# A change to a kernel

A Trainium2 kernel in raw Bass. Each change is traced through the code before it is run; then its result is given, and at the end why.

## The inputs

From the reference program:

~~~python
kernel_name = 'mk_adaln_d1_jaxref_r8_dee7d3'
~~~

The reference program's inputs, by name, type and shape:

~~~text
L0_attn_hidden_states: float32 [16, 256, 256]
L0_attn_wq_a: float32 [192, 256]
L0_attn_q_norm_w: float32 [192]
L0_attn_wq_b: float32 [3072, 192]
L0_attn_wkv_a: float32 [128, 256]
L0_attn_kv_norm_w: float32 [64]
L0_attn_wkv_b: float32 [4096, 64]
L0_attn_wo: float32 [256, 2048]
L0_ffn_router_weight: float32 [256]
L0_ffn_router_bias: float32 [1]
L0_ffn_w1: float32 [256, 1024]
L0_ffn_b1: float32 [1024]
L0_ffn_w2: float32 [1024, 256]
L0_ffn_b2: float32 [256]
L0_c: float32 [16, 256]
L0_wmod: float32 [256, 1536]
~~~

## The kernel

This version passes the check below. Parts that the changes do not touch are left out, as marked.

~~~python
from contextlib import ExitStack
import numpy as np
import concourse.bass as bass
from concourse import mybir
F32 = mybir.dt.float32
F32R = mybir.dt.float32r
ACT = mybir.ActivationFunctionType
ALU = mybir.AluOpType
P = 128
B, S, D = 16, 256, 256
NH, QL, KL, DR, DN, DV = 16, 192, 64, 64, 128, 128
DFF = 1024
NT = S // P
KD = D // P
NP = NH // 2
NG = NP // 4
# ... lines 17 to 19 left out
NF = DFF // P
# ... lines 21 to 28 left out
def adaln_layer(nc, x, q_norm_w, router_w, router_b, w1, b1, w2, b2, wmod, c_cols, wa_cols, wqn_rows, wqp_cols, wkv_rows,
                wo_cols, kw_both, ident_in, mask_in, rope_rows, rope_tokens, out):
    mod_rows = nc.dram_tensor("mod_rows", (B, 4 * D), F32, kind="Internal").ap()
    with ExitStack() as ctx:
# ... lines 33 to 36 left out
        banks = ctx.enter_context(nc.psum_tensor("bank", [P, 8, 512], F32))
        bank = [banks[:, i, :] for i in range(8)]
        x_sb = sb("x_sb", [P, B * NT * D])
        ident = sb("ident", [P, P])
# ... lines 41 to 56 left out
        act_hi = sb("act_hi", [P, NF * S], F32R, t_ctx)
        act_lo = sb("act_lo", [P, NF * S], F32R, t_ctx)
# ... lines 59 to 62 left out
        act_full = sb("act_full", [P, NF * S])
# ... lines 64 to 82 left out
        mod_g = sb("mod_g", [P, 2, D])
        h2 = sb("h2", [P, 2, NT * D])
        h2_n = sb("h2_n", [P, NT * D])
# ... lines 86 to 155 left out
        f_sum = sb("f_sum", [P, NT * D])
        f_mix = sb("f_mix", [P, NT * D])
        f_gate = sb("f_gate", [P, NT * D])
        f_out = sb("f_out", [P, 2, NT * D])
        f_wg = sb("f_wg", [P, NT * D])
        f_bw = sb("f_bw", [P, NT * D])
        f_rest = sb("f_rest", [P, NT * D])
# ... lines 163 to 212 left out
        a_qgen = sem("a_qgen")
        a_rot = sem("a_rot")
        a_latq = sem("a_latq")
# ... lines 216 to 231 left out
        ld_ffn = [sem("ld_w1"), sem("ld_w2")]
        ld_ffn_small = sem("ld_ffn_small")
        ld_modh = [sem("ld_modh_even"), sem("ld_modh_odd")]
        ld_modg = [sem("ld_modg_even"), sem("ld_modg_odd")]
# ... lines 236 to 242 left out
        f_h2 = sem("f_h2")
        f_rout = sem("f_rout")
        f_tanh = sem("f_tanh")
        f_summed = sem("f_summed")
        f_ht = sem("f_ht")
# ... lines 248 to 250 left out
        f_act = sem("f_act")
        f_lo = sem("f_lo")
        f_down = sem("f_down")
        f_mixed = sem("f_mixed")
        f_half = sem("f_half")
        f_own = sem("f_own")
        f_weight = sem("f_weight")
        f_bias = sem("f_bias")
        f_scaled_last = sem("f_scaled_last")
        f_gated = sem("f_gated")
        f_done = sem("f_done")
        stored = [sem("stored_even"), sem("stored_odd")]
# ... lines 263 to 279 left out
        def last_batches(b, n):
            return isinstance(b, int) and b + n >= B
        block = ctx.enter_context(nc.Block())
        @block.sync
        def _(sp):
# ... lines 285 to 292 left out
            sp.dma_start(ident[:, :], ident_in).then_inc(ld_ident, 16)
# ... lines 294 to 318 left out
            def load_g(b, slot):
                sp.dma_start(mod_g[:, slot, :], mod_rows[bass.ds(b, 1), 3 * D:4 * D].broadcast_to([P, D])).then_inc(ld_modg[slot], 16)
# ... lines 321 to 329 left out
            sp.dma_start(w1_nat.rearrange("p (k n) -> p k n", k=KD), w1.rearrange("(k p) n -> p k n", p=P)).then_inc(ld_ffn[0], 16)
            sp.dma_start(w2_nat.rearrange("p (k n) -> p k n", k=NF), w2.rearrange("(k p) n -> p k n", p=P)).then_inc(ld_ffn[1], 16)
            def next_h(b, slot):
                sp.wait_ge(f_h2, b + 1)
                load_h(b + 2, slot)
            def next_g(b, slot):
                sp.wait_ge(f_gated, b + 1)
                load_g(b + 2, slot)
            def store(b, slot):
                sp.wait_ge(f_done, b + 1)
# ... lines 340 to 352 left out
            for t in range(NT):
                sp.wait_ge(f_done, B + t)
# ... lines 355 to 358 left out
        def _(pe):
# ... lines 360 to 374 left out
            def turn_x(n):
# ... lines 376 to 380 left out
                for k in range(KD):
                    for t in range(NT):
                        last = nc.tensor.transpose(bank[0][:, k * S + t * P:k * S + t * P + P],
                                                   xhat[:, n % 2, t * D + k * P:t * D + k * P + P], ident[:, :])
                last.then_inc(p_ht, 1)
            def project_x(n, t):
# ... lines 387 to 391 left out
                for k in range(KD):
                    c0 = k * S + t * P
                    last = mm(bank[2 + 2 * (n % 2) + t][:, 0:WA], h_t[:, n % 2, c0:c0 + P], wa_t[:, k * WA:k * WA + WA],
                              start=(k == 0), stop=(k == KD - 1))
                last.then_inc(p_proj, 1)
            def turn_q(n):
# ... lines 398 to 403 left out
                for t in range(NT):
                    nc.tensor.transpose(to[:, t * P:t * P + P], qn[:, n % 2, t * P:t * P + P], ident[:, :])
                nc.tensor.transpose(to[:, S:S + P], qn[:, n % 2, S:NT * QL], ident[:, :]).then_inc(p_tq, 1)
            def turn_k(n):
# ... lines 408 to 410 left out
                for t in range(NT):
                    last = nc.tensor.transpose(bank[6][:, t * P:t * P + P], keys[:, n % 2, t, :], ident[:, :])
# ... lines 413 to 444 left out
            def modulation(n):
# ... lines 446 to 450 left out
                for k in range(KD):
                    last = mm(bank[7][0:B, :], silu_t[:, k * B:k * B + B], wmod_late[:, k, n * 512:n * 512 + 512],
                              start=(k == 0), stop=(k == KD - 1))
                last.then_inc(s_mod, 1)
            def queries(b, p):
                if p == 0:
                    pe.wait_ge(q_hi_done, 2 * (b + 1))
                if later(b, 1) or p >= 1:
                    pe.wait_ge(a_latq, NP * b + p)
                else:
                    pe.wait_ge(p_hsb, B)
                w = [slice(p * 256 + tile * P, p * 256 + tile * P + P) for tile in range(2)]
# ... lines 463 to 472 left out
                last.then_inc(a_qgen, 1)
            def scores(b, p, first=False):
# ... lines 475 to 478 left out
                for j in range(2):
                    if not first:
# ... lines 481 to 486 left out
            def turn_probs(b, p):
                u = NP * b + p
                pe.wait_ge(a_norm, u + 1)
                for j in range(2):
                    if later(b, 1) or p >= 1:
                        pe.wait_ge(a_pt[j], u)
                    for n in range(3):
                        last = nc.tensor.transpose(bank[3 + j][:, n * P:n * P + P], probs[:, p % 2, j, n * P:n * P + P], ident[:, :])
                    last.then_inc(a_ptr, 1)
            def weigh(b, g):
                n2 = NG * b + g
# ... lines 498 to 511 left out
            def project(b, g, half, pairs):
                n2 = NG * b + g
                pe.wait_ge(a_olo, 2 * n2 + half + 1)
                if g == 0 and half == 0:
                    if later(b, 1):
                        pe.wait_ge(a_gated, b)
                    else:
                        pe.wait_ge(p_kq, B)
                for i in pairs:
                    w = slice((4 * g + 2 * half + i) * D, (4 * g + 2 * half + i) * D + D)
                    for t in range(NT):
                        last = three(bank[7][:, t * D:t * D + D], (o_hi[:, i * S + t * P:i * S + t * P + P], o_lo[:, i * S + t * P:i * S + t * P + P]),
                                     (wout_hi[:, w], wout_lo[:, w]), g == 0 and half == 0 and i == 0 and t == 0,
                                     g == NG - 1 and half == 1 and i == 1, skip_group_check=True)
                if 1 in pairs:
                    last.then_inc(a_out, 1)
            def before(b, p, lag):
# ... lines 529 to 534 stand in the diff
                    if first and p == 0:
                        turn_q(B - 1)
                        turn_k(B - 1)
                    if not first or p >= 2:
                        turn_probs(*before(b, p, 2))
                    if p + 2 < NP:
                        queries(b, p + 2)
                    elif not last:
# ... lines 543 to 548 stand in the diff
                        project(*group(b, p, 7), 1, (0,))
                    if p % 4 == 0 and not first:
                        project(*group(b, p, 8), 1, (1,))
            def turn_h(b, slot):
# ... lines 553 to 559 stand in the diff
                for j in range(2):
                    f = 2 * g + j
                    for k in range(KD):
                        w = slice(k * DFF + f * P, k * DFF + f * P + P)
                        last = three(bank[g][:, j * S:j * S + S], (w1_hi[:, w], w1_lo[:, w]),
                                     (h2_hi[:, k * S:k * S + S], h2_lo[:, k * S:k * S + S]), k == 0, k == KD - 1)
# ... lines 566 to 591 left out
                    turn_k(b - 1)
            turn_q(B - 2)
            turn_k(B - 2)
            attention(0, first=True)
# ... lines 596 to 604 stand in the diff
            weigh(B - 1, NG - 1)
            up_first(2)
            project(B - 1, NG - 1, 0, (0, 1))
            up_first(3)
            project(B - 1, NG - 1, 1, (0, 1))
            leave(pe, "tensor")
            def down(b, slot, first=False):
                if not first:
                    pe.wait_ge(f_summed, b)
                for g in range(NF // 2):
                    if first:
                        pe.wait_ge(f_w, NF // 2 + g + 1)
                    pe.wait_ge(f_lo, (NF // 2) * b + g + 1)
                    for f in (2 * g, 2 * g + 1):
                        for t in range(NT):
                            a = slice(f * S + t * P, f * S + t * P + P)
                            done = three(bank[4 + t][:, 0:D], (act_hi[:, a], act_lo[:, a]),
                                         (w2_hi[:, f * D:f * D + D], w2_lo[:, f * D:f * D + D]), f == 0, f == NF - 1)
                    if g == 1:
                        turn_h(b + 1, 1 - slot)
                done.then_inc(f_down, 1)
            def up(b):
                pe.wait_ge(f_hsplit, b + 1)
                for g in range(NF // 2):
                    pe.wait_ge(f_act, (b - 1) * (NF // 2) + g + 1)
                    up_part(b, g)
            def down_last():
                b = B - 1
                pe.wait_ge(f_summed, b)
# ... lines 634 to 640 stand in the diff
                    done.then_inc(f_half, 1)
            down(0, 0, first=True)
            with pe.Fori(0, (B - 2) // 2) as i:
                for slot in range(2):
# ... lines 645 to 649 left out
        def _(dve):
# ... lines 651 to 666 left out
            v.tensor_tensor(silu_t[:, :], c_t[:, :], sig_t[:, :], ALU.mult).then_inc(silu_done, 1)
            def statistics(i, part=0, parts=1):
# ... lines 669 to 671 left out
                for n in range(n0 + part * size, n0 + part * size + size):
                    last = v.bn_stats(bn_raw[:, n, :], x_sb[:, n * D:n * D + D])
# ... lines 674 to 676 left out
            def moments(i):
                c = slice(*GROUPS[i])
                even, odd = bn_raw[:, c, 0:3], bn_raw[:, c, 3:6]
                v.tensor_tensor(tok_mean[:, c], even[:, :, 1], odd[:, :, 1], ALU.add)
                v.tensor_tensor(tok_gap[:, c], even[:, :, 1], odd[:, :, 1], ALU.subtract)
                link(v.tensor_tensor(tok_m2[:, c], even[:, :, 2], odd[:, :, 2], ALU.add))
                link(v.scalar_tensor_tensor(out=tok_gap2[:, c], in0=tok_gap[:, c], scalar=0.25, in1=tok_gap[:, c],
                                            op0=ALU.mult, op1=ALU.mult))
                link(v.scalar_tensor_tensor(out=tok_shift[:, c], in0=tok_m2[:, c], scalar=1.0 / D, in1=tok_gap2[:, c],
                                            op0=ALU.mult, op1=ALU.add))
                v.tensor_scalar_add(tok_var[:, c], tok_shift[:, c], LN_EPS).then_inc(var_done, 1)
            def shift(i):
                c = slice(*GROUPS[i])
                dve.wait_ge(rstd_done, i + 1)
                link(v.scalar_tensor_tensor(out=tok_shift[:, c], in0=tok_mean[:, c], scalar=-0.5, in1=tok_rstd[:, c],
                                            op0=ALU.mult, op1=ALU.mult))
            def normed(n):
                if n >= 2:
                    dve.wait_ge(p_ht, n - 1)
                for t in range(NT):
                    g = n * NT + t
                    last = v.tensor_scalar(xhat[:, n % 2, t * D:t * D + D], x_sb[:, g * D:g * D + D],
                                           tok_rstd[:, g:g + 1], tok_shift[:, g:g + 1], ALU.mult, ALU.add)
                last.then_inc(p_xhat, 1)
            def rows(n):
# ... lines 702 to 710 left out
                for c0, n0, n1 in ((0, 0, P), (S, P, QL)):
                    v.tensor_tensor(qn[:, s, c0:c0 + NT * (n1 - n0)].rearrange("p (t c) -> p t c", t=NT), src[:, :, n0:n1],
                                    r[:, :, 0:1].broadcast_to([P, NT, n1 - n0]), ALU.mult)
                v.tensor_tensor(keys[:, s, :, 0:KL], src[:, :, QL:QL + KL], r[:, :, 1:2].broadcast_to([P, NT, KL]), ALU.mult)
                v.tensor_tensor(kr_cos[:, s, :, :], src[:, :, r0:r2], rope_tok[:, :, 0:DR], ALU.mult)
                v.tensor_tensor(kr_sin[:, s, :, 0:DR // 2], src[:, :, r1:r2], rope_tok[:, :, DR:DR + DR // 2], ALU.mult)
                v.tensor_tensor(kr_sin[:, s, :, DR // 2:DR], src[:, :, r0:r1], rope_tok[:, :, DR + DR // 2:2 * DR],
                                ALU.mult).then_inc(p_rows, 1)
# ... lines 719 to 723 left out
            def absorb(b):
                kind, m = fold(b)
                src = bank[7]
                if kind == 0:
                    dve.wait_ge(s_wq_hi, m + 1)
                    v.scalar_tensor_tensor(out=lat_part(wq_lo0[:, :], m), in0=src[:, 0:S].rearrange("p (n c) -> p n c", n=2), scalar=qw[:, 0:1],
                                           in1=lat_part(wq_hi0[:, :].bitcast(F32), m), op0=ALU.mult, op1=ALU.subtract)
                    v.scalar_tensor_tensor(out=lat_part(wq_hl1[KW1:P, :], m), in0=src[0:KW1, S:2 * S].rearrange("p (n c) -> p n c", n=2),
                                           scalar=qw[0:KW1, 1:2], in1=lat_part(wq_hl1[0:KW1, :].bitcast(F32), m),
                                           op0=ALU.mult, op1=ALU.subtract).then_inc(s_wq_lo, 1)
                if kind == 1:
                    dve.wait_ge(s_wout_hi, m + 1)
                    w = slice(2 * m * D, 2 * m * D + 2 * D)
                    v.scalar_tensor_tensor(out=wout_lo[:, w], in0=src[:, :], scalar=kw_col[:, 0:1], in1=wout_hi[:, w].bitcast(F32),
                                           op0=ALU.mult, op1=ALU.subtract).then_inc(s_wout_free, 1)
            def pe_low(i):
# ... lines 740 to 743 left out
                v.scalar_tensor_tensor(out=pe_part(lo, g), in0=nat[:, g * NP // 2:(g + 1) * NP // 2, :], scalar=w,
                                       in1=pe_part(hi.bitcast(F32), g), op0=ALU.mult, op1=ALU.subtract).then_inc(pe_lo_done, 1)
# ... lines 746 to 748 left out
            def split_q(b, part):
                dve.wait_ge(q_hi_done, 2 * b + part + 1)
                if part == 0:
                    last = v.tensor_tensor(q_lo0[:, :], qn_t0[:, bass.ds(b * S, S)], q_hi0[:, :].bitcast(F32), ALU.subtract)
                else:
                    for t in range(NT):
                        row, col = slice(t * KW1, t * KW1 + KW1), slice(t * P, t * P + P)
                        last = v.tensor_tensor(q_lo1[0:KW1, col], qn_t1[row, bass.ds(b * P, P)], q_hi1[row, col].bitcast(F32), ALU.subtract)
                last.then_inc(q_split, 1)
            def masked(b, p):
                u = NP * b + p
                if not isinstance(b, int) or u >= 2:
                    dve.wait_ge(a_exp, 2 * (u - 1))
                for j in range(2):
# ... lines 763 to 765 left out
                    v.tensor_tensor_reduce(out=o[:, 0:P], in0=s[:, 0:P], in1=mask_pad[:, P:2 * P], scale=-SCALE, scalar=3.0e38,
                                           op0=ALU.add, op1=ALU.min, accum_out=m[:, 2 * j:2 * j + 1])
                    v.tensor_tensor_reduce(out=o[:, P:SCORE], in0=s[:, P:SCORE], in1=mask_pad[:, :], scale=-SCALE, scalar=3.0e38,
                                           op0=ALU.add, op1=ALU.min, accum_out=m[:, 2 * j + 1:2 * j + 2]).then_inc(a_masked, 1)
            def rotate(b, p):
                u = NP * b + p
                dve.wait_ge(a_qgen, u + 1)
                if not isinstance(b, int) or u >= 2:
                    dve.wait_ge(a_query, u - 1)
                src = bank[0][:, S:2 * S]
                v.tensor_tensor(pe_cos[:, p % 2, :], src, rope[:, 0:S], ALU.mult)
                v.stream_shuffle(pe_rot[:, p % 2, :], src, SWAP16).then_inc(a_rot, 1)
            def keep_pt(b, p):
                u = NP * b + p
                dve.wait_ge(a_ptr, 2 * u + 1)
                if not isinstance(b, int) or u >= 4:
                    dve.wait_ge(a_pv, NG * b + p // 4)
                v.tensor_copy(pt[:, p % 4, 0, :], bank[3][:, 0:SCORE]).then_inc(a_pt[0], 1)
            def invert(b, p):
                u = NP * b + p
                dve.wait_ge(a_exp, 2 * (u + 1))
                if not isinstance(b, int) or u >= 2:
                    dve.wait_ge(a_norm, u - 1)
                v.reciprocal(row_inv[:, p % 2, :], row_sum[:, p % 2, :]).then_inc(a_inv, 1)
            def split_o(b, g, half):
                dve.wait_ge(a_ohi, 2 * (NG * b + g) + half + 1)
                v.tensor_tensor(o_lo[:, :], bank[5 + half][:, :], o_hi[:, :].bitcast(F32), ALU.subtract).then_inc(a_olo, 1)
            def gate(b, t):
                if t == 0:
                    dve.wait_ge(a_out, 2 * NG * (b + 1))
                    dve.wait_ge(gate_loaded, 16 * (b + 1))
                    dve.wait_ge(gated_free, b + 1)
                last = v.tensor_tensor(gated[:, t * D:t * D + D], bank[7][:, t * D:t * D + D], gate_a[:, :], ALU.mult)
                if t == NT - 1:
                    last.then_inc(a_gated, 1)
            def before(b, p, lag):
                return (b, p - lag) if p >= lag else (b - 1, p - lag + NP)
            def group(b, p, lag):
# ... lines 804 to 817 stand in the diff
                    if p + 2 < NP:
                        rotate(b, p + 2)
                    elif not last:
                        rotate(b + 1, p + 2 - NP)
                    if last and p == 0:
                        variance(0)
                    if last and p == 2:
# ... lines 825 to 834 stand in the diff
                        split_q(b + 1, 0)
                        split_q(b + 1, 1)
            def chain(b, n, ins):
                ins.then_inc(vec_step, 1)
                dve.wait_ge(vec_step, 2 * b + base + n)
            def variance(b):
                if isinstance(b, int) and b == B - 1:
                    dve.wait_ge(gated_free, B + 1)
                for t in range(NT):
                    last = v.bn_stats(f_bn[:, t, :], x_sb[:, bass.ds((b * NT + t) * D, D)])
# ... lines 845 to 850 left out
            def normed2(b, first=False):
                dve.wait_ge(f_rstd_done, b + 1)
                v.scalar_tensor_tensor(out=f_shift[:, :], in0=f_stat[:, :, 0], scalar=-1.0, in1=f_rstd[:, :],
                                       op0=ALU.mult, op1=ALU.mult).then_inc(f_shifted, 1)
                if not first:
                    dve.wait_ge(f_scaled, b)
                dve.wait_ge(f_shifted, b + 1)
                for t in range(NT):
                    last = v.tensor_scalar(h2_n[:, t * D:t * D + D], x_sb[:, bass.ds((b * NT + t) * D, D)],
                                           f_rstd[:, t:t + 1], f_shift[:, t:t + 1], ALU.mult, ALU.add)
                last.then_inc(f_xhat, 1)
            def low_w(n):
                dve.wait_ge(f_hi_w, n + 1)
                g = n % (NF // 2)
                if n < NF // 2:
                    v.tensor_tensor(w1_part(w1_lo[:, :], g), w1_part(w1_nat, g), w1_part(w1_hi[:, :].bitcast(F32), g),
                                    ALU.subtract).then_inc(f_w, 1)
                else:
                    v.tensor_tensor(w2_part(w2_lo[:, :], g), w2_part(w2_nat, g), w2_part(w2_hi[:, :].bitcast(F32), g),
                                    ALU.subtract).then_inc(f_w, 1)
# ... lines 871 to 876 stand in the diff
                v.tensor_tensor(act_lo[:, a], act_full[:, a], act_hi[:, a].bitcast(F32), ALU.subtract).then_inc(f_lo, 1)
            statistics(0)
            shift(0)
            normed(0)
# ... lines 881 to 921 left out
                rows(b)
            keep_k(B - 2)
            base = step[0]
            attention(0, first=True)
# ... lines 926 to 937 stand in the diff
                split_o(B - 1, NG - 1, half)
            leave(dve, "vector")
            def score(b, slot):
                dve.wait_ge(f_h2, b + 1)
                if not isinstance(b, int) or b >= 2:
                    dve.wait_ge(f_tanh, b - 1)
                carry_wait()
                for t in range(NT):
                    last = v.tensor_tensor_reduce(out=rout_junk[:, t, :], in0=h2[:, slot, t * D:t * D + D], in1=rw_row[:, :],
                                                  scale=1.0, scalar=0.0, op0=ALU.mult, op1=ALU.add,
                                                  accum_out=rout[:, slot, t:t + 1])
                last.then_inc(f_rout, 1)
            def mix(b, slot):
                dve.wait_ge(f_down, b + 1)
                if not isinstance(b, int) or b >= 1:
                    dve.wait_ge(f_gated, b)
                for t in range(NT):
                    v.tensor_tensor(f_sum[:, t * D:t * D + D], bank[4 + t][:, 0:D], b2_row[:, :], ALU.add)
                dve.wait_ge(f_tanh, b + 1)
                last = v.tensor_scalar(rout_w[:, slot, :], rout_t[:, slot, :], 1.0, 0.5, ALU.add, ALU.mult)
                last.then_inc(f_summed, 1)
                dve.wait_ge(f_summed, b + 1)
                for t in range(NT):
                    last = v.scalar_tensor_tensor(out=f_mix[:, t * D:t * D + D], in0=f_sum[:, t * D:t * D + D],
                                                  scalar=rout_w[:, slot, t:t + 1], in1=h2[:, slot, t * D:t * D + D],
                                                  op0=ALU.mult, op1=ALU.add)
                last.then_inc(f_mixed, 1)
            def finish_last():
                dve.wait_ge(f_tanh, B)
                v.tensor_scalar(rout_w[:, 1, :], rout_t[:, 1, :], 1.0, 0.5, ALU.add, ALU.mult).then_inc(f_summed, 1)
                dve.wait_ge(f_summed, B)
                dve.wait_ge(ld_modg[1], 16 * (B // 2))
                for t in range(NT):
                    last = v.tensor_scalar(f_wg[:, t * D:t * D + D], mod_g[:, 1, :], rout_w[:, 1, t:t + 1], None, ALU.mult)
                last.then_inc(f_weight, 1)
                dve.wait_ge(f_weight, 1)
                wide = b2_row[:, :].rearrange("p (a d) -> p a d", a=1).broadcast_to([P, NT, D])
# ... lines 975 to 982 stand in the diff
                    col = slice(t * D, t * D + D)
                    dve.wait_ge(f_half, t + 1)
                    v.tensor_tensor(f_mix[:, col], bank[4 + t][:, 0:D], f_wg[:, col], ALU.mult).then_inc(f_scaled_last, 1)
                    dve.wait_ge(f_scaled_last, t + 1)
                    v.tensor_tensor(f_out[:, 1, col], f_mix[:, col], f_rest[:, col], ALU.add).then_inc(f_done, 1)
            def products(b):
                split_act(b, 0)
                if not last_batches(b, 2):
# ... lines 991 to 997 stand in the diff
                    normed2(b + 2)
# ... lines 999 to 1004 stand in the diff
            products(0)
            for t in range(NT):
                gate(B - 1, t)
            enter(dve, "vector", 1)
            dve.wait_ge(ld_ffn_small, 16 * 4)
# ... lines 1010 to 1016 stand in the diff
                feed(2 * i + 1, 1)
            feed(B - 4, 0)
            feed(B - 3, 1)
# ... lines 1020 to 1023 left out
        def _(act):
# ... lines 1025 to 1027 left out
            act.dma_start(x_sb[:, n0 * D:n1 * D].rearrange("p (n d) -> p n d", d=D),
# ... lines 1029 to 1037 left out
            def modulated(n):
# ... lines 1039 to 1043 left out
                for k in range(KD):
# ... lines 1045 to 1081 left out
            def round_q(b, part):
                src = bass.ds(b * S, S)
                if isinstance(b, int) and b == 0:
                    act.wait_ge(p_kq, 1)
                if part == 0:
                    if not isinstance(b, int) or b >= 1:
                        act.wait_ge(a_qgen, NP * b)
# ... lines 1089 to 1094 left out
            def swap_key(b, half):
                if half == 0 and (not isinstance(b, int) or b >= 2):
                    act.wait_ge(a_score, 2 * NP * (b - 1))
                if isinstance(b, int) and b == 0:
                    act.wait_ge(p_kk, 1)
                own, other = slice(half * 64, half * 64 + 64), slice(64 - half * 64, P - half * 64)
                a(key_sw[own, bass.ds((b % 2) * S, S)], key_t[other, bass.ds(b * S, S)], ACT.Copy).then_inc(k_swapped, 1)
            def latent_rows(b, p):
                u = NP * b + p
                act.wait_ge(a_rot, u + 1)
                if not isinstance(b, int) or u >= 2:
# ... lines 1106 to 1108 left out
                a(query[64:128, p % 2, S:2 * S], src[64:128, 0:S], ACT.Copy).then_inc(a_latq, 1)
            def exps(b, p, j):
                u = NP * b + p
                if j == 0 and (not isinstance(b, int) or u >= 2):
# ... lines 1113 to 1115 left out
                for t, c in enumerate((slice(0, P), slice(P, SCORE))):
# ... lines 1117 to 1120 left out
            def keep_pt(b, p):
                u = NP * b + p
                act.wait_ge(a_ptr, 2 * u + 2)
                if not isinstance(b, int) or u >= 4:
                    act.wait_ge(a_pv, NG * b + p // 4)
                a(pt[:, p % 4, 1, :], bank[4][:, 0:SCORE], ACT.Copy).then_inc(a_pt[1], 1)
            def keep_latent(b):
                if not isinstance(b, int) or b >= 1:
                    act.wait_ge(a_pv, NG * b)
# ... lines 1130 to 1133 left out
            def round_o(b, g, half):
                n2 = NG * b + g
                act.wait_ge(a_pv, n2 + 1)
                if not isinstance(b, int) or n2 >= 1 or half:
                    act.wait_ge(a_out, 2 * n2 + half)
                a(o_hi[:, :], bank[5 + half][:, :], ACT.Copy).then_inc(a_ohi, 1)
            def before(b, p, lag):
                return (b, p - lag) if p >= lag else (b - 1, p - lag + NP)
            def group(b, p, lag):
                return (b, (p - lag) // 4) if p >= lag else (b - 1, (p - lag + NP) // 4)
            def attention(b, first=False, last=False):
                for p in range(NP):
                    if p + 1 < NP:
# ... lines 1147 to 1156 stand in the diff
                        keep_q(B - 1)
                    exps(b, p, 0)
                    if p in (0, 4) and not last:
                        swap_key(b + 1, p // 4)
                    if p == 5 and not last:
# ... lines 1162 to 1172 stand in the diff
                    act.wait_ge(f_up, (NF // 2) * b)
                a(h2_hi[:, :], bank[0 if first else 6][:, :], ACT.Copy).then_inc(f_hhi, 1)
            def high_w(n):
                g = n % (NF // 2)
                if n < NF // 2:
                    a(w1_part(w1_hi[:, :], g), w1_part(w1_nat, g), ACT.Copy).then_inc(f_hi_w, 1)
                else:
                    a(w2_part(w2_hi[:, :], g), w2_part(w2_nat, g), ACT.Copy).then_inc(f_hi_w, 1)
# ... lines 1181 to 1200 left out
                    swap_key(0, b - 7)
            keep_q(B - 2)
            keep_latent(0)
            attention(0, first=True)
# ... lines 1205 to 1212 stand in the diff
                high_w(4 + n)
            round_o(B - 1, NG - 1, 0)
            a(warm[:, :], half_neg[:, 0:1], ACT.Gelu_apprx_tanh)
            round_o(B - 1, NG - 1, 1)
            leave(act, "scalar")
            def gelus(b, first=False):
                if first:
                    act.wait_ge(f_w, NF // 2)
                else:
                    act.wait_ge(f_down, b)
                for g in range(NF // 2):
# ... lines 1224 to 1229 stand in the diff
            def router(b, slot):
                act.wait_ge(f_rout, b + 1)
                if not isinstance(b, int) or b >= 2:
                    act.wait_ge(f_mixed, b - 1)
                a(rout_t[:, slot, :], rout[:, slot, :], ACT.Tanh, bias=rb_col[:, 1:2], scale=0.5).then_inc(f_tanh, 1)
            gelus(0, True)
# ... lines 1236 to 1243 stand in the diff
                    router(2 * i + 2 + slot, slot)
            gelus(B - 1)
        @block.gpsimd
        def _(pool):
# ... lines 1248 to 1256 left out
            def token_rstd(i):
                c = slice(*GROUPS[i])
                pool.wait_ge(var_done, i + 1)
                g.tensor_tensor(tok_rstd[:, c], tok_var[:, c], half_neg[:, c], ALU.pow).then_inc(rstd_done, 1)
            def scale_kv(n):
# ... lines 1262 to 1265 left out
                g.tensor_tensor(part, part, kw_row[:, :].rearrange("p (a c) -> p a c", a=1).broadcast_to([P, 4, KL]),
                                ALU.mult).then_inc(kv_scaled, 1)
            def rms(n):
                s = n % 2
                pool.wait_ge(p_sq, 2 * n + 2)
                link(g.tensor_tensor(rms_var[:, s, :], sumsq[:, s, :], rms_eps[:, :], ALU.add))
# ... lines 1272 to 1274 left out
            def finish_keys(n):
# ... lines 1276 to 1278 left out
                for t in range(NT):
# ... lines 1280 to 1282 left out
                    last = g.tensor_tensor(dst, runs(kr_cos[:, s, t, :]), runs(kr_sin[:, s, t, :]), ALU.add)
                last.then_inc(p_norm, 1)
            def limited_gates(part):
# ... lines 1286 to 1295 left out
                if part == 2:
                    link(g.tensor_tensor(up, up, side, ALU.mult))
                if part == 3:
                    link(g.tensor_scalar(side, raw[:, 0::3, :], 0.0, None, ALU.is_lt))
                if part == 4:
                    link(g.tensor_tensor(down, down, side, ALU.mult))
                if part == 5:
                    link(g.tensor_tensor(lim[:, 0::3, :], up, down, ALU.add))
                if part == 6:
                    g.tensor_scalar(lim[:, 1, :], raw[:, 2, :], 1.0, None, ALU.add)
                    g.tensor_copy(lim[:, 2, :], raw[:, 1, :]).then_inc(mod_out_done, 1)
            base_u = B + 1 + 7
            def finish_rope(b, p):
                u = NP * b + p
                pool.wait_ge(a_rot, u + 1)
                g.tensor_tensor(pe_rot[:, p % 2, :], pe_rot[:, p % 2, :], rope[:, S:2 * S], ALU.mult).then_inc(pool_step, 1)
                done = 2 * u + base_u - (1 if isinstance(b, int) and u == 0 else 0)
                pool.wait_ge(pool_step, done + 1)
                pool.wait_ge(a_latq, u + 1)
                g.tensor_tensor(query[0:64, p % 2, S:2 * S], pe_rot[0:64, p % 2, :], pe_cos[0:64, p % 2, :], ALU.add).then_inc(pool_step, 1)
                pool.wait_ge(pool_step, done + 2)
                g.tensor_tensor(query[64:128, p % 2, 0:S], pe_rot[64:128, p % 2, :], pe_cos[64:128, p % 2, :], ALU.add).then_inc(a_query, 1)
                pool.wait_ge(a_query, u + 1)
            def normalise(b, p):
# ... lines 1320 to 1322 left out
                for t, (c0, n) in enumerate(((0, P), (P, S))):
                    part = probs[:, p % 2, :, c0:c0 + n]
                    last = g.tensor_tensor(part, part, inv[:, :, t:t + 1].broadcast_to([P, 2, n]), ALU.mult)
                last.then_inc(a_norm, 1)
            def rstd(b):
                pool.wait_ge(f_var_done, b + 1)
                g.tensor_tensor(f_rstd[:, :], f_var[:, :], half_neg[:, 0:NT], ALU.pow).then_inc(f_rstd_done, 1)
            def scale_rows(b, slot, nth):
                pool.wait_ge(ld_modh[slot], 16 * nth)
                pool.wait_ge(f_xhat, b + 1)
                for t in range(NT):
                    last = g.tensor_tensor(h2_m[:, t * D:t * D + D], h2_n[:, t * D:t * D + D], mod_h[:, slot, 0:D], ALU.mult)
                last.then_inc(f_scaled, 1)
            def shift_rows(b, slot):
                pool.wait_ge(f_scaled, b + 1)
                if not isinstance(b, int) or b >= 2:
                    pool.wait_ge(f_mixed, b - 1)
                for t in range(NT):
                    last = g.tensor_tensor(h2[:, slot, t * D:t * D + D], h2_m[:, t * D:t * D + D], mod_h[:, slot, D:2 * D], ALU.add)
                last.then_inc(f_h2, 1)
                pool.wait_ge(f_h2, b + 1)
            def add_out(b):
                pool.wait_ge(a_gated, b + 1)
                rows = x_sb[:, bass.ds(b * NT * D, NT * D)]
                g.tensor_tensor(rows, rows, gated[:, :], ALU.add).then_inc(gated_free, 1)
                pool.wait_ge(gated_free, b + 2)
            def attention(b, first=False, last=False):
                for p in range(NP):
                    if p + 1 < NP:
                        finish_rope(b, p + 1)
                    elif not last:
# ... lines 1354 to 1360 stand in the diff
                    if last and p == 2:
# ... lines 1362 to 1369 stand in the diff
            rms(0)
            for b in range(B):
                if b == B - 2:
                    pool.wait_ge(ld_rope, 32)
# ... lines 1374 to 1385 left out
                if b in (4, 5, 6, 8, 9, 10, 11):
                    limited_gates((4, 5, 6, 8, 9, 10, 11).index(b))
            attention(0, first=True)
            with pool.Fori(1, B - 1) as b:
# ... lines 1390 to 1395 stand in the diff
                pool.wait_ge(ld_modg[slot], 16 * (before + 1))
                if not isinstance(before, int) or before:
                    pool.wait_ge(stored[slot], 16 * before)
                for t in range(NT):
                    last = g.tensor_tensor(f_gate[:, t * D:t * D + D], f_mix[:, t * D:t * D + D], mod_g[:, slot, :], ALU.mult)
                last.then_inc(f_gated, 1)
                pool.wait_ge(f_gated, b + 1)
                g.tensor_tensor(f_out[:, slot, :], f_gate[:, :], x_sb[:, bass.ds(b * NT * D, NT * D)], ALU.add).then_inc(f_done, 1)
                pool.wait_ge(f_done, b + 1)
            def ahead(b, slot, nth):
                rstd(b)
                scale_rows(b, slot, nth)
            def two_steps(i):
# ... lines 1409 to 1413 left out
                if not isinstance(i, int) or i < B // 2 - 2:
# ... lines 1415 to 1417 left out
            ahead(2, 0, 2)
            add_out(B - 1)
            enter(pool, "gpsimd", 1)
            two_steps(0)
# ... lines 1422 to 1436 stand in the diff
    rows = [DN + half * 32 + g * 16 + j for half, g in RUNS for j in range(16)]
    heads = wq_b.reshape(NH, DN + DR, QL)
    return {"c_cols": c.reshape(B, KD, P).transpose(2, 1, 0).reshape(P, KD * B),
            "wa_cols": np.concatenate([wq_a, wkv_a]).reshape(WA, KD, P).transpose(2, 1, 0).reshape(P, KD * WA),
# ... lines 1441 to 1445 left out
def shape_constants():
# ... lines 1447 to 1455 left out
    return {"ident": np.eye(P, dtype=f), "mask": masks, "rope_rows": rows.astype(f), "rope_tokens": tokens.astype(f)}
def kernel(**inputs):
# ... lines 1458 to 1462 left out
    given["L0_ffn_b1"] = given["L0_ffn_b1"].reshape(NF, P).T
# ... lines 1464 to 1472 left out
~~~

## The check

Each version is built for the chip and then run in the instruction-level simulator with its race detector on. The run must end, and the outputs must be finite and agree with the reference within bounds. A version can fail by a data race, a semaphore race, a deadlock, NaN or inf, wrong values, a read of memory that it has not written, or a refusal by the build. The simulator fills memory that was never written with NaN and refuses most reads of bytes that still belong to an earlier tile.

## Change 1, to the kernel above

~~~diff
--- before.py
+++ after.py
@@ -529,6 +529,14 @@
                 return (b, p - lag) if p >= lag else (b - 1, p - lag + NP)
             def group(b, p, lag):
                 return (b, (p - lag) // 4) if p >= lag else (b - 1, (p - lag + NP) // 4)
+            def turn_first():
+                pe.wait_ge(f_h2, 1)
+                pe.wait_ge(a_latq, NP * B)
+                for k in range(KD):
+                    for t in range(NT):
+                        last = nc.tensor.transpose(bank[0][:, k * S + t * P:k * S + t * P + P],
+                                                   h2[:, 0, t * D + k * P:t * D + k * P + P], ident[:, :])
+                last.then_inc(f_ht, 1)
             def attention(b, first=False, last=False):
                 for p in range(NP):
                     scores(b, p, first and p == 0)
@@ -543,6 +551,8 @@
                         queries(b + 1, p + 2 - NP)
                     if p % 4 == 1 and (not first or p >= 5):
                         weigh(*group(b, p, 5))
+                    if last and p == 6:
+                        turn_first()
                     if p % 4 == 2 and (not first or p >= 6):
                         project(*group(b, p, 6), 0, (0, 1))
                     if p % 4 == 3 and (not first or p >= 7):
@@ -553,7 +563,7 @@
                 pe.wait_ge(f_h2, b + 1)
                 for k in range(KD):
                     for t in range(NT):
-                        last = nc.tensor.transpose(bank[0 if isinstance(b, int) and b == 0 else 6][:, k * S + t * P:k * S + t * P + P],
+                        last = nc.tensor.transpose(bank[6][:, k * S + t * P:k * S + t * P + P],
                                                    h2[:, slot, t * D + k * P:t * D + k * P + P], ident[:, :])
                 last.then_inc(f_ht, 1)
             def up_part(b, g):
@@ -596,9 +606,8 @@
             with pe.Fori(1, B - 1) as b:
                 attention(b)
             attention(B - 1, last=True)
-            turn_h(0, 0)
+            project(B - 1, NG - 2, 1, (1,))
             turn_probs(B - 1, NP - 2)
-            project(B - 1, NG - 2, 1, (1,))
             up_first(0)
             turn_probs(B - 1, NP - 1)
             up_first(1)
@@ -634,7 +643,7 @@
                 for t in range(NT):
                     for f in range(NF):
                         if t == 0:
-                            pe.wait_ge(f_lo, (NF // 2) * b + f // 2 + 1)
+                            pe.wait_ge(f_lo, (NF // 2) * b + f // 2 + 1 + (1 if f == NF - 1 else 0))
                         a = slice(f * S + t * P, f * S + t * P + P)
                         done = three(bank[4 + t][:, 0:D], (act_hi[:, a], act_lo[:, a]),
                                      (w2_hi[:, f * D:f * D + D], w2_lo[:, f * D:f * D + D]), f == 0, f == NF - 1)
@@ -804,14 +813,18 @@
                 return (b, (p - lag) // 4) if p >= lag else (b - 1, (p - lag + NP) // 4)
             def attention(b, first=False, last=False):
                 for p in range(NP):
+                    if last and p >= NP - 2:
+                        invert(b, p - 1)
+                        split_o(b, 0, p - NP + 2)
                     masked(b, p)
                     if first and p == 0:
                         keep_k(B - 1)
                     if not first or p >= 1:
-                        invert(*before(b, p, 1))
+                        if not last or p < NP - 2:
+                            invert(*before(b, p, 1))
                     if p == 5 and not first:
                         gate(b - 1, 1)
-                    if p % 4 in (2, 3) and (not first or p >= 6):
+                    if p % 4 in (2, 3) and (not first or p >= 6) and (not last or p < NP - 2):
                         split_o(*group(b, p, 4 + p % 4), p % 4 - 2)
                     if not first or p >= 2:
                         keep_pt(*before(b, p, 2))
@@ -825,10 +838,10 @@
                         normed2(0, True)
                     if last and p == 5:
                         variance(1)
+                    if last and p == NP - 2:
+                        low_w(0)
                     if last and p == NP - 1:
-                        normed2(1)
-                        low_w(0)
-                        low_w(1)
+                        split_h(0)
                     if p == 4 and not first:
                         gate(b - 1, 0)
                     if p == 5 and not last:
@@ -871,6 +884,10 @@
             def split_h(b):
                 dve.wait_ge(f_hhi, b + 1)
                 v.tensor_tensor(h2_lo[:, :], bank[0 if isinstance(b, int) and b == 0 else 6][:, :], h2_hi[:, :].bitcast(F32), ALU.subtract).then_inc(f_hsplit, 1)
+            def split_last(f):
+                dve.wait_ge(f_act, (NF // 2) * B + f - NF + 2)
+                a = slice(f * S, f * S + S)
+                v.tensor_tensor(act_lo[:, a], act_full[:, a], act_hi[:, a].bitcast(F32), ALU.subtract).then_inc(f_lo, 1)
             def split_act(b, g):
                 dve.wait_ge(f_act, (NF // 2) * b + g + 1)
                 a = slice(g * 512, g * 512 + 512)
@@ -926,12 +943,13 @@
             with dve.Fori(1, B - 1) as b:
                 attention(b)
             attention(B - 1, last=True)
+            keep_pt(B - 1, NP - 2)
             invert(B - 1, NP - 1)
-            split_h(0)
+            low_w(1)
             low_w(2)
+            keep_pt(B - 1, NP - 1)
             low_w(3)
-            keep_pt(B - 1, NP - 2)
-            keep_pt(B - 1, NP - 1)
+            normed2(1)
             for n in range(4):
                 low_w(4 + n)
             for half in range(2):
@@ -975,8 +993,9 @@
                 v.tensor_tensor(f_bw[:, :].rearrange("p (t d) -> p t d", t=NT), f_wg[:, :].rearrange("p (t d) -> p t d", t=NT), wide,
                                 ALU.mult).then_inc(f_bias, 1)
                 dve.wait_ge(f_bias, 1)
-                dve.wait_ge(f_own, 1)
-                v.tensor_tensor(f_rest[:, :], f_bw[:, :], f_sum[:, :], ALU.add).then_inc(f_bias, 1)
+                dve.wait_ge(f_own, 2)
+                dve.wait_ge(f_done, B - 1)
+                v.tensor_tensor(f_rest[:, :], f_bw[:, :], h2_n[:, :], ALU.add).then_inc(f_bias, 1)
                 dve.wait_ge(f_bias, 2)
                 dve.wait_ge(stored[1], 16 * (B // 2 - 1))
                 for t in range(NT):
@@ -991,7 +1010,11 @@
                     variance(b + 2)
                 split_act(b, 1)
                 split_act(b, 2)
-                split_act(b, 3)
+                if last_batches(b, 1):
+                    split_last(NF - 2)
+                    split_last(NF - 1)
+                else:
+                    split_act(b, 3)
                 if not last_batches(b, 1):
                     split_h(b + 1)
                 if not last_batches(b, 2):
@@ -999,6 +1022,9 @@
             def feed(b, slot, last=False):
                 mix(b - 1, 1 - slot)
                 products(b)
+                if isinstance(b, int) and b == 1:
+                    score(1, 1)
+                    dve.wait_ge(f_rout, 2)
                 if not last:
                     score(b + 1, 1 - slot)
             dve.wait_ge(f_w, NF)
@@ -1010,7 +1036,6 @@
             v.tensor_scalar(rb_col[:, 1:2], rb_col[:, 0:1], 0.5, None, ALU.mult)
             score(0, 0)
             dve.wait_ge(f_rout, 1)
-            score(1, 1)
             feed(1, 1)
             with dve.Fori(1, B // 2 - 2) as i:
                 feed(2 * i, 0)
@@ -1147,10 +1172,18 @@
                         latent_rows(b, p + 1)
                     elif not last:
                         latent_rows(b + 1, 0)
+                    if last and p == NP - 2:
+                        act.wait_ge(a_qgen, NP * B)
+                        act.wait_ge(ld_ffn[0], 16)
+                        high_w(0)
                     if p % 4 in (2, 3) and (not first or p >= 6):
                         round_o(*group(b, p, 4 + p % 4), p % 4 - 2)
                     if p == 2 and not first:
                         keep_latent(b)
+                    if last and p == NP - 2:
+                        high_w(1)
+                    if last and p == NP - 1:
+                        round_h(0, True)
                     if not first or p >= 2:
                         keep_pt(*before(b, p, 2))
                     if first and p == 0:
@@ -1162,11 +1195,6 @@
                         round_q(b + 1, 0)
                         round_q(b + 1, 1)
                     exps(b, p, 1)
-                    if last and p >= NP - 2:
-                        act.wait_ge(a_qgen, NP * B)
-                        act.wait_ge(ld_ffn[0], 16)
-                        for n in range(2):
-                            high_w(2 * (p - NP + 2) + n)
             def round_h(b, first=False):
                 act.wait_ge(f_ht, b + 1)
                 if not first:
@@ -1205,8 +1233,9 @@
             with act.Fori(1, B - 1) as b:
                 attention(b)
             attention(B - 1, last=True)
-            round_h(0, True)
             keep_pt(B - 1, NP - 2)
+            high_w(2)
+            high_w(3)
             keep_pt(B - 1, NP - 1)
             act.wait_ge(ld_ffn[1], 16)
             for n in range(4):
@@ -1224,6 +1253,8 @@
                     act.wait_ge(f_up, (NF // 2) * b + g + 1)
                     for j in range(2):
                         f = 2 * g + j
+                        if f == NF - 1 and isinstance(b, int) and b == B - 1:
+                            last.then_inc(f_act, 1)
                         for dst in (act_hi, act_full):
                             last = a(dst[:, f * S:f * S + S], bank[g][:, j * S:j * S + S], ACT.Gelu_apprx_tanh, bias=b1_col[:, f:f + 1])
                     last.then_inc(f_act, 1)
@@ -1236,8 +1267,14 @@
             round_h(1)
             enter(act, "scalar", 1)
             router(0, 0)
+            gelus(1)
+            round_h(2)
             router(1, 1)
-            with act.Fori(0, (B - 2) // 2) as i:
+            router(2, 0)
+            gelus(2)
+            round_h(3)
+            router(3, 1)
+            with act.Fori(1, (B - 2) // 2) as i:
                 for slot in range(2):
                     gelus(2 * i + 1 + slot)
                     round_h(2 * i + 2 + slot)
@@ -1354,7 +1391,7 @@
                         finish_rope(b + 1, 0)
                     if not first or p >= 1:
                         normalise(b, p - 1) if p else normalise(b - 1, NP - 1)
-                    if p == 6 and not first:
+                    if p == (7 if last else 6) and not first:
                         add_out(b - 1)
                     if last and p == 1:
                         rstd(0)
@@ -1362,8 +1399,6 @@
                         scale_rows(0, 0, 1)
                     if last and p == 4:
                         shift_rows(0, 0)
-                    if last and p == 6:
-                        rstd(1)
             pool.sem_inc(gated_free, 1)
             for i in range(3):
                 token_rstd(i)
@@ -1390,6 +1425,7 @@
                 attention(b)
             attention(B - 1, last=True)
             normalise(B - 1, NP - 1)
+            rstd(1)
             leave(pool, "gpsimd")
             def finish(b, slot, before):
                 pool.wait_ge(f_mixed, b + 1)
@@ -1422,15 +1458,13 @@
             with pool.Fori(1, B // 2 - 2) as i:
                 two_steps(i)
             two_steps(B // 2 - 2)
+            pool.wait_ge(ld_modg[1], 16 * (B // 2))
+            for t in range(NT):
+                last = g.tensor_tensor(h2_n[:, t * D:t * D + D], h2[:, 1, t * D:t * D + D], mod_g[:, 1, :], ALU.mult)
+            last.then_inc(f_own, 1)
+            pool.wait_ge(f_own, 1)
+            g.tensor_tensor(h2_n[:, :], h2_n[:, :], x_sb[:, (B - 1) * NT * D:B * NT * D], ALU.add).then_inc(f_own, 1)
             finish(B - 2, 0, B // 2 - 1)
-            pool.wait_ge(ld_modg[1], 16 * (B // 2))
-            pool.wait_ge(f_summed, B - 1)
-            for t in range(NT):
-                last = g.tensor_tensor(f_gate[:, t * D:t * D + D], h2[:, 1, t * D:t * D + D], mod_g[:, 1, :], ALU.mult)
-            last.then_inc(f_gated, 1)
-            pool.wait_ge(f_gated, B)
-            pool.wait_ge(f_mixed, B - 1)
-            g.tensor_tensor(f_sum[:, :], f_gate[:, :], x_sb[:, (B - 1) * NT * D:B * NT * D], ALU.add).then_inc(f_own, 1)
 INS = ['L0_attn_hidden_states', 'L0_attn_q_norm_w', 'L0_ffn_router_weight', 'L0_ffn_router_bias', 'L0_ffn_w1', 'L0_ffn_b1', 'L0_ffn_w2',
        'L0_ffn_b2', 'L0_wmod']
 def laid_out(c, wq_a, wkv_a, wq_b, wkv_b, wo, kv_norm):
~~~

### Trace

1. The hunks, in order.
- PE: new `turn_first()` writes `bank[0]` from `h2` slot 0 after `f_h2`≥1 and `a_latq`≥NP*B. It is called at p==6 of the last attention.
- PE: `turn_h` always uses `bank[6]`. After attention, `project(B-1, NG-2, 1, (1,))` moves ahead of `turn_probs(B-1, NP-2)`.
- PE: `down_last` waits one more `f_lo` for f=7.
- DVE: for p≥6 in the last attention, `invert` and `split_o` go before `masked`. `low_w(0)` is at p=6, `split_h(0)` at p=7.
- DVE: new `split_last`. The tail order becomes keep_pt 6, invert 7, low_w 1 and 2, keep_pt 7, low_w 3, `normed2(1)`.
- DVE: `finish_last` waits `f_own`≥2 and `f_done`≥B-1, and reads `h2_n`. `products` splits the last group in two. `score(1,1)` moves into `feed(1,1)`.
- ACT: `high_w(0)`, `high_w(1)` at p=6, `round_h(0, True)` at p=7, `high_w(2)`, `high_w(3)` in the tail. `gelus(B-1)` adds an `f_act` increment. The first trip of the router loop is peeled.
- Pool: `add_out(B-2)` moves to p=7, `rstd(1)` to after the last `normalise`. The own term goes to `h2_n` before `finish(B-2)`.

2. `bank[0]` at PE p=6. Could a reader still hold it? `queries(b,7)` is PE p=5 (p+2<NP). DVE `rotate(b,7)` reads `bank[0][:, S:2*S]` at p=5 and increments `a_rot` on its second read. ACT `latent_rows(b,7)` waits `a_rot` u+1 and increments `a_latq` to 128=NP*B. `pe.wait_ge(a_latq, NP * B)` therefore follows both readers. No later `queries` exists for b=15. The write covers KD*S=512 columns, one bank. Closed.

3. Who writes `h2` slot 0? Pool `shift_rows(0, 0)` at p==4 increments `f_h2` to 1. `pe.wait_ge(f_h2, 1)` closes it.

4. Readers of the transpose. ACT `round_h(0, True)` waits `f_ht`≥1 and reads bank 0. DVE `split_h(0)` waits `f_hhi`≥1 and reads bank 0 (b is int 0), so the two reads are ordered. `turn_h(1,…)` is the first surviving `turn_h` call, with bank 6, and `round_h(1)` and `split_h(1)` also use 6. Consistent.

5. Is there a cycle at p=6 of the last attention (b=15)? DVE starts with `invert(b,5)`: `a_exp` 2*(u+1) comes from ACT p=5, and `a_norm`≥u-1 is normalise of p=3, Pool p=4. Then `split_o(b,0,0)` waits `a_ohi`≥61, from ACT `round_o(b,0,0)` at p=6. ACT before it: `latent_rows(b,7)` (rotate at DVE p=5), `a_qgen`≥128 (PE p=5), `ld_ffn[0]`, `high_w(0)`. `round_o` waits `a_pv`≥31 (weigh at PE p=5) and `a_out`≥60 (PE p=0). None needs DVE p=6. The old `group(b,6,6)` gave (b,0), half 0, so the arguments are the same.

6. The SP wait before the w1 load is left out. ACT now waits `ld_ffn[0]` ahead of exps(b,6) instead of after it. The printed lines show no dependence of that load on exps(b,6), so it stays a residual risk.

7. p=7. DVE `invert(b,6)` needs exps(b,6), ACT p=6, which needs masked(b,6), DVE p=6. `split_o(b,0,1)` needs ACT `round_o` half 1, with `a_out`≥61. That comes from PE p=6 `project(b,0,0)`, placed after `turn_first`, and it waits `a_olo`≥61 from DVE p=6. PE p=6 needs Pool p≤5 and ACT's `a_latq`. ACT `round_h(0)` needs PE p=6 only. DVE then runs masked(b,7), keep_pt(b,5), and `split_h(0)` after ACT `round_h`. No cycle.

8. Does moving `add_out(B-2)` to Pool p=7 stall it? It waits `a_gated`≥15, from `gate(b-1,1)` at DVE p=5. `gate(B-1,0)` waits `gated_free`≥16 and comes after attention. Ordered.

9. Tail. PE: project, turn_probs 6 (`a_norm` from Pool p=7, whose `a_inv` is DVE's first p=7 instruction; `a_pt` up to p=5), up_first(0), turn_probs 7, up_first(1). DVE: keep_pt 6 needs turn_probs 6. invert 7 needs exps(b,7). low_w(1) needs `f_hi_w`≥2 from ACT p=6. low_w(2) needs high_w(2), which follows ACT keep_pt 6. `low_w(0)` and `split_h(0)` precede keep_pt 6, so up_first(0) can be fed. turn_probs 7 needs invert 7 and keep_pt 6, both ahead of keep_pt 7. The low_w order stays 0..7, so `f_w` counts keep their meaning. The head of `up_first` is left out.

10. `normed2(1)` waits `f_rstd_done`≥2. Pool `rstd(1)` follows `normalise(B-1,7)`, which needs only invert 7, earlier on DVE. `f_var_done`≥2 comes from variance(1) at p=5, and `f_scaled`≥1 from scale_rows(0). Can variance(2) overwrite the statistics before `rstd(1)` reads them? It is in products(0), after normed2(1) waited on `rstd(1)`. Closed.

11. Last-batch counts, NF=8. Before b=15, `f_act` is 60. Groups 0..2 give 61..63. At f=7 the new line puts an increment on f=6's `act_full` write, 64; the last gives 65. `split_last(6)` waits 64+6-8+2=64, and `split_last(7)` waits 65. `f_lo` reaches 64 and 65. PE waits 60+3+1=64 for f=6 and 65 for f=7. Slices 1536:1792 and 1792:2048 are disjoint and cover group 3. `last_batches(14,1)` is 15≥16, false. Exact.

12. `feed(1,1)`: mix(0) needs `f_tanh`≥1 (router 0). products(1) needs gelus(1), now directly after router(0), and split_h(2) needs round_h(2), before router(1). `shift_rows(2)` needs `f_mixed`≥1, already done by mix(0). Then score(1,1) gives `f_rout`=2, the wait orders `rout_junk`, and score(2,0) gives 3. ACT routers 1 and 2 follow. mix(1), in feed(2), waits `f_tanh`≥2. Could batch 3 overwrite `h2` slot 1 before score(1) reads it? `shift_rows(3,1)` waits `f_mixed`≥2, after score(1). The peeled ACT sequence is gelus 1, 2 and round_h 2, 3. The loop from i=1 continues with gelus 3, round_h 4, router 4 and ends at router 15. Nothing is repeated or lost.

13. Own term. Pool writes `h2_n` after `two_steps(6)`. The last DVE write of `h2_n` is normed2(15), ordered by `f_xhat`; the last Pool read is scale_rows(15), covered by `pool.wait_ge(f_scaled, b + 1)` in `shift_rows`. `h2` slot 1 is final after that function's `f_h2` wait. The body of two_steps is partly left out, though `finish(B-2)` alone remaining fits 14 and 15 being shifted there. The in-place add waits `f_own`≥1; DVE waits 2 before reading. All operands are SBUF, which GPSIMD may touch.

14. `ld_modg[1]`≥128 before finish(14): load_g(15) needs `f_gated`≥14, from finish(13), not finish(14). SP order in part is left out, but no printed dependence loops back.

15. The removed wait chain also protected `f_mix`: DVE overwrites it in `finish_last`, while Pool finish(14) reads it. `dve.wait_ge(f_done, B - 1)` =15 follows that read. `f_done` 16 and 17 come only after 15, so no wait for 15 is met by another engine's increment. `f_gated` now stops at 15. Printed waiters, mix(14) with 14 and next_g(13) with 14, are satisfied.

16. Earlier `h2_hi`/`h2_lo` writes: their allocations are left out, so an overlay with attention buffers cannot be tested. `w1_hi` still sits behind `a_qgen`≥NP*B.

17. Weighing: every count and order that is printed closes. The riskiest new access is PE's early write of `bank[0]` inside attention, closed by `pe.wait_ge(a_latq, NP * B)`; next is the `f_mix` overwrite, closed by the `f_done` wait. The remaining doubt is in unseen overlays and SP waits. The forecast is a pass.

Verdict before the run: it passes the check (chance of passing: 77 in 100).

### Result

The version passed the check. It also gave the right result on a Trainium2 chip.

## Why change 1 passed

A near version failed with a data race:

~~~text
RaceCondition: Single-core race (core 0)
WRITE(f_mix) without proper synchronization with prior op READ(f_mix) which is Pool instruction #889, but this WRITE is only synchronized with Pool instructions through #888.
Prior Instruction I-5577 :  PL TensorTensor wait:S[stored_even]>=112 out=[dt.float32@f_gate_set:[[512, 128], [1, 256]]] in=[dt.float32@f_mix_set:[[512, 128], [1, 256]], dt.float32@mod_g_set:[[512, 128], [1, 256]]] op=AluOpType.mult 
[cut]
~~~

From that version to this one:

~~~diff
--- before.py
+++ after.py
@@ -995,4 +995,5 @@
                 dve.wait_ge(f_bias, 1)
                 dve.wait_ge(f_own, 2)
+                dve.wait_ge(f_done, B - 1)
                 v.tensor_tensor(f_rest[:, :], f_bw[:, :], h2_n[:, :], ALU.add).then_inc(f_bias, 1)
                 dve.wait_ge(f_bias, 2)
~~~

The easiest place to break was the last reuse of `f_mix`. The change moves the Pool's own-term work, and its `f_own` increments, ahead of `finish(B - 2, 0, B // 2 - 1)`. That call still reads `f_mix` in its two `f_gate` multiplies. In `finish_last`, DVE then overwrites `f_mix[:, col]`.

Before the change, the single `f_own` increment came after `finish(B - 2)`. `dve.wait_ge(f_own, 1)` therefore also covered those reads. Afterwards `f_own`≥2 proves the Pool's work only through the in-place `h2_n` add, which precedes them.

The near version lacked `dve.wait_ge(f_done, B - 1)`. Its message names the prior read as Pool #889, a TensorTensor reading `f_mix` and `mod_g` into `f_gate` with `stored_even`>=112. That is 16 * (B // 2 - 1) = 112, the wait in `finish(14)`. The write is ordered only through #888, likely the second `f_own` add. The message does not print the writing instruction; it is likely the `f_mix[:, col]` multiply.

The added wait asks for 15. `finish(14)` raises `f_done` to 15 on its `f_out` add, after `pool.wait_ge(f_gated, b + 1)` has confirmed both multiplies. DVE's own `f_done` increments come later and give 16 and 17, so they cannot meet it. The rule, that a wait orders a write only behind the instructions its semaphore proves complete, comes from the message; the counts come from the code.

The trace in hindsight. The forecast was right. Step 15 decided it: it found that the lost wait order had protected `f_mix`, and closed it with `f_done`≥15. Step 17 ranked that second, behind `bank[0]`.

Step 5 is false in "`a_out`≥60 (PE p=0)". At p=0, `project(*group(b, p, 8), 1, (1,))` is for group (14, 0) and gives 58. Count 60 comes at PE p=4, group (14, 1), half 1. That is still before p=6, so the absence of a cycle stands.

Steps 6, 13, 14 and 16 leaned partly on left-out lines: the SP wait before the w1 load, the body of `two_steps`, SP order, and the overlays of `h2_hi` and `h2_lo`. The simulator pass settles these for the checker; the chip run gave the right result.

To carry over. When a semaphore increment is moved ahead of other work on its engine, list every buffer that its waiter reads or overwrites, and check that each earlier write of it between the old and new place, and each earlier read of one that is overwritten (here `f_mix`), is still proved complete, as here by a wait.
